# A change to a kernel

A Trainium2 kernel in raw Bass. Each change is traced through the code before it is run; then its result is given, and at the end why.

## The inputs

From the reference program:

~~~python
kernel_name = 'mk_xattn_ffn_d2_seqx_r4_6cc0a0'
~~~

The reference program's inputs, by name, type and shape:

~~~text
x: float32 [4, 512, 256]
ctx_768: float32 [4, 1024, 192]
L0_xattn_w_q: float32 [256, 1024]
L0_xattn_w_k: float32 [192, 1024]
L0_xattn_w_v: float32 [192, 1024]
L0_xattn_w_o: float32 [1024, 256]
L0_xattn_b_o: float32 [256]
L0_ffn_gate_weight: float32 [32, 256]
L0_ffn_e_score_correction_bias: float32 [32]
L0_ffn_experts_gate_up: float32 [32, 256, 256]
L0_ffn_experts_down: float32 [32, 256, 128]
L0_ffn_shared_gate_w: float32 [256, 256]
L0_ffn_shared_up_w: float32 [256, 256]
L0_ffn_shared_down_w: float32 [256, 256]
L1_xattn_Wq: float32 [256, 1024]
L1_xattn_Wk: float32 [192, 1024]
L1_xattn_Wv: float32 [192, 1024]
L1_xattn_Wo: float32 [1024, 256]
L1_xattn_bo: float32 [256]
L1_ffn_up: float32 [8, 512, 256]
L1_ffn_gate: float32 [8, 512, 256]
L1_ffn_down: float32 [8, 256, 512]
L1_ffn_router: float32 [8, 256]
L1_ffn_w_up_s: float32 [512, 256]
L1_ffn_w_gate_s: float32 [512, 256]
L1_ffn_w_down_s: float32 [256, 512]
~~~

## The kernel

This version passes the check below. Parts that the changes do not touch are left out, as marked.

~~~python
import concourse.bass as bass
from concourse import mybir
from contextlib import ExitStack
F32 = mybir.dt.float32
F32R = mybir.dt.float32r
I32 = mybir.dt.int32
ALU = mybir.AluOpType
ACT = mybir.ActivationFunctionType
AX = mybir.AxisListType
ds = bass.ds
P = 128
BATCH, SEQ, DIM = 4, 512, 256
SKV, CTXD = 1024, 192
HEADS, DH = 16, 64
TOK = BATCH * SEQ
NT = TOK // P
KD = DIM // P
HP = HEADS // 2
QT = SEQ // P
KVT = SKV // P
WCOL = (KD + 4) * P
MCOL = 2 * KD * P + DIM
BANK = 512
BLK = TOK // BANK
SCALE = DH ** -0.5
ORDER = ["K0", "P6", 0, 1, "K1", 2, "P7", 3, "V0", 4, "Q", 5, "V1", 6, 7, "V2", "V3"]
LATE = 2
EPS = 1e-5
LAYERS = [
    dict(experts=32, per=1, shared=2, groups=8, top_groups=4, top=6, scale=2.5),
    dict(experts=8, per=4, shared=4, groups=0, top_groups=0, top=1, scale=1.0),
]
SORTED = LAYERS[1]
TILES = NT + SORTED["experts"] - 1
HID = SORTED["per"] * P
ECOL = 2 * KD * HID + SORTED["per"] * DIM
def build(nc, x, ctx_top, ctx_bot, layer_in, out):
    stack = ExitStack()
    def scope():
        return ExitStack()
    with stack:
        def sb(where, name, shape, dt=F32):
            return where.enter_context(nc.sbuf_tensor(name, shape, dt))
        def sems(where, prefix, names):
            return {n: where.enter_context(nc.semaphore(f"{prefix}_{n}")) for n in names.split()}
        ident = sb(stack, "ident", [P, P])
        ones = sb(stack, "ones", [P, DH])
        xnT_hi = sb(stack, "xnT_hi", [P, KD, TOK], F32R)
        xnT_lo = sb(stack, "xnT_lo", [P, KD, TOK], F32R)
        xres = sb(stack, "xres", [P, NT, DIM])
        ctx_scope = stack.enter_context(scope())
        ctx_hi = sb(ctx_scope, "ctx_hi", [P, BATCH * SKV], F32R)
        ctx_lo = sb(ctx_scope, "ctx_lo", [P, BATCH * SKV], F32R)
        ctx_hl = sb(ctx_scope, "ctx_hl", [P, BATCH * SKV], F32R)
        sorted_x = nc.dram_tensor("sorted_x", (TILES * P, DIM), F32, kind="Internal").ap()
        sorted_y = nc.dram_tensor("sorted_y", (TILES * P, DIM), F32, kind="Internal").ap()
        psum = stack.enter_context(nc.psum_tensor("psum", [P, 8 * BANK], F32))
        x_tiles = x.rearrange("(t p) d -> p t d", p=P)
        out_tiles = out.rearrange("(t p) d -> p t d", p=P)
        def bank(n, width=BANK):
            return psum[:, n * BANK:n * BANK + width]
        def norm_phase(tag, xres, source=None, keep=None, wipe=None, clear=(), prefetch=None):
            NG = NT // 2
            NCH = 2 * BATCH
            with scope() as s:
                stats = sb(s, tag + "stats", [P, NT, 6])
                mean = sb(s, tag + "mean", [P, NT])
                var = sb(s, tag + "var", [P, NT])
# ... lines 69 to 74 stand in the diff
                    xn, xn_groups = keep[:, :, :].rearrange("p (g i) d -> p g i d", i=2), NG
                if source is not None:
# ... lines 77 to 84 stand in the diff
                        return slice((n % BATCH) * SKV, (n % BATCH + 1) * SKV)
                    def group_bank(g):
                        return bank(g % 2).rearrange("p (k t) -> p k t", k=KD)
                    @block.sync
                    def _(sp):
                        if source is not None:
                            for half in range(2):
                                tiles = slice(half * NG, (half + 1) * NG)
                                sp.dma_start(xres[:, tiles, :], source[:, tiles, :]).then_inc(sem[f"x{half}"], 16)
                            for n in range(NCH):
                                src = ctx_top if n < BATCH else ctx_bot
                                sp.dma_start(stage[:, n, :], src[:, chunk(n)]).then_inc(sem[f"staged{n}"], 16)
                        if prefetch is not None:
                            prefetch(sp)
                        if wipe is not None:
                            sp.wait_ge(sem["zero"], 1)
                            sp.dma_start(wipe.rearrange("(t p) d -> p t d", p=P),
                                         zeros[:, :].unsqueeze(1).broadcast_to([P, wipe.shape[0] // P, DIM])).then_inc(sem["wiped"], 16)
                            sp.wait_ge(sem["wiped"], 16)
                    @block.gpsimd
                    def _(pool):
                        for used in clear:
                            pool.sem_clear(used)
                        if wipe is not None:
                            nc.gpsimd.memset(zeros[:, :], 0.0).then_inc(sem["zero"], 1)
                        if source is not None:
                            nc.gpsimd.memset(ident[:, :], 0.0).then_inc(sem["id"], 1)
                            nc.gpsimd.memset(ones[:, :], 1.0).then_inc(sem["id"], 1)
# ... lines 113 to 144 stand in the diff
                                for k in range(KD):
                                    last = nc.tensor.transpose(group_bank(g)[:, k, t * P:(t + 1) * P],
                                                               xn[:, g % xn_groups, t, k * P:(k + 1) * P], ident[:, :])
                            last.then_inc(sem["tr"], 1)
                    @block.vector
                    def _(dve):
                        for t in range(NT):
                            if source is not None and t % NG == 0:
                                dve.wait_ge(sem[f"x{t // NG}"], 16)
                            nc.vector.bn_stats(stats[:, t, :], xres[:, t, :]).then_inc(sem["stat"], 1)
                        dve.wait_ge(sem["stat"], NT)
                        n = 0
                        def link(ins):
                            nonlocal n
                            n += 1
                            ins.then_inc(sem["batch"], 1)
                            dve.wait_ge(sem["batch"], n)
                        me, se, mo, so = (stats[:, :, i] for i in (1, 2, 4, 5))
                        link(nc.vector.tensor_tensor(mean[:, :], me, mo, ALU.add))
                        link(nc.vector.tensor_scalar(mean[:, :], mean[:, :], 0.5, None, ALU.mult))
                        link(nc.vector.tensor_tensor(dif[:, :], me, mo, ALU.subtract))
                        link(nc.vector.tensor_tensor(dif[:, :], dif[:, :], dif[:, :], ALU.mult))
                        link(nc.vector.tensor_scalar(dif[:, :], dif[:, :], DIM / 4.0, None, ALU.mult))
                        link(nc.vector.tensor_tensor(var[:, :], se, so, ALU.add))
                        link(nc.vector.tensor_tensor(var[:, :], var[:, :], dif[:, :], ALU.add))
                        link(nc.vector.tensor_scalar(var[:, :], var[:, :], 1.0 / DIM, EPS, ALU.mult, ALU.add))
                        dve.wait_ge(sem["sqrt"], 1)
                        link(nc.vector.reciprocal(rstd[:, :], std[:, :]))
                        link(nc.vector.tensor_tensor(dif[:, :], var[:, :], rstd[:, :], ALU.mult))
# ... lines 174 to 187 stand in the diff
                                normalise(g + 1)
                            dve.wait_ge(sem["hi"], g + 1)
# ... lines 190 to 200 stand in the diff
            with scope() as s:
                raw = sb(s, tag + "raw", [P, WCOL])
                w_split = sb(s, tag + "w_split", [P, 2, WCOL], F32R)
                w_hi, w_lo = w_split[:, 0, :], w_split[:, 1, :]
                wo_sb = sb(s, tag + "wo", [P, DIM])
                k_hl = sb(s, tag + "k_hl", [P, 2, 2, SKV], F32R)
                k_hs = sb(s, tag + "k_hs", [P, 2, 2, SKV], F32R)
                q_hh = sb(s, tag + "q_hh", [P, 2, 2, SEQ], F32R)
                q_lm = sb(s, tag + "q_lm", [P, 2, 2, SEQ], F32R)
                v = sb(s, tag + "v", [P, 2, KVT, P])
                probs = sb(s, tag + "probs", [P, 2, KVT, SEQ])
                psums = sb(s, tag + "psums", [P, 2, SEQ])
                row_max = sb(s, tag + "row_max", [P, QT, P])
                inv = sb(s, tag + "inv", [P, SEQ])
                o_sb = inv
                out_sb = sb(s, tag + "out_sb", [P, 2, 2 * DIM])
                bias_sb = inv[:, 0:DIM]
                sem = attention_sems
                with nc.Block() as block:
                    O, TOTAL = bank(4), bank(5)
                    PIECES = ["K0", "K1", "V0", "Q", "V1", "V2", "V3"]
                    RING = dict(K0=7, K1=6, V0=7, Q=6, V1=7, V2=6, V3=7, OUT0=6, OUT1=7, MT=6)
                    NP = len(PIECES)
                    VALUES = ["V0", "V1", "V2", "V3"]
                    NV = len(VALUES)
                    LOWS = ["K0", "K1", "Q"]
                    HEAD = [slice(0, DH), slice(DH, P)]
                    def slot(n):
                        return psum[:, (n % 2) * 2 * BANK:(n % 2) * 2 * BANK + 2 * BANK]
                    def halves(piece):
                        return bank(RING[piece]).rearrange("p (n w d) -> p n w d", n=2, w=2)
                    WQ = [slice(k * P, (k + 1) * P) for k in range(KD)]
                    WK = [slice((KD + k) * P, (KD + k + 1) * P) for k in range(2)]
                    WV = [slice((KD + 2 + k) * P, (KD + 3 + k) * P) for k in range(2)]
                    def half_of(piece):
                        n = int(piece[1])
                        return slice(n * BANK, (n + 1) * BANK)
                    def run(eng, segment):
                        segment(0, 0, first=True)
                        with eng.Fori(0, HP - 1) as hp:
                            for b in range(1, BATCH + 1):
                                segment(hp, b)
                        for b in range(1, BATCH):
                            segment(HP - 1, b, ahead=b < BATCH - 1)
                    @block.sync
                    def _(sp):
                        sp.dma_start(raw[:, :], weights[0, :, :]).then_inc(sem["raw"], 16)
                        sp.dma_start(bias_sb, bias.partition_broadcast(P)).then_inc(sem["bias"], 16)
                        sp.dma_start(wo_sb[:, :], wo[0, :, :]).then_inc(sem["wo"], 16)
                        with sp.Fori(0, HP - 1) as hp:
                            sp.wait_ge(sem["wlo"], hp + 1)
                            sp.dma_start(raw[:, :], weights[ds(hp + 1, 1), :, :].rearrange("a p c -> (a p) c"))\
                                .then_inc(sem["raw"], 16)
                            sp.wait_ge(sem["out"], hp * (2 * BATCH) + 2 * BATCH)
                            sp.dma_start(wo_sb[:, :], wo[ds(hp + 1, 1), :, :].rearrange("a p c -> (a p) c"))\
                                .then_inc(sem["wo"], 16)
                    @block.gpsimd
                    def _(pool):
                        for par in range(2):
                            for h in range(2):
                                nc.gpsimd.memset(k_hs[DH:DH + 1, par, h, :].bitcast(F32), 1.0).then_inc(sem["one"], 1)
                        pool.wait_ge(sem["one"], 4)
                        nc.gpsimd.memset(row_max[:, :, :], 0.0).then_inc(sem["one"], 1)
                        pool.wait_ge(sem["one"], 5)
                        pool.wait_ge(sem["bias"], 16)
                        for t in range(NT):
                            nc.gpsimd.tensor_tensor(xres[:, t, :], xres[:, t, :], bias_sb, ALU.add).then_inc(sem["biased"], 1)
                        def accumulate(hp, b):
                            i = hp * BATCH
                            n = 0
                            for kv in range(1, KVT):
                                for h in range(2):
                                    pool.wait_ge(sem["exp"], i * 8 + (8 * b + 2 * (kv // 2) + h + 1))
                                    if kv > 1:
                                        pool.wait_ge(sem["acc"], i * (2 * KVT - 2) + ((2 * KVT - 2) * b + n - 1))
                                    a = probs[:, h, 0, :] if kv == 1 else psums[:, h, :]
                                    nc.gpsimd.tensor_tensor(psums[:, h, :], a, probs[:, h, kv, :], ALU.add).then_inc(sem["acc"], 1)
                                    n += 1
                        def add_output(hp, b):
                            o = hp * (2 * BATCH)
                            for half in range(2):
                                t = (b % BATCH) * QT + 2 * half
                                rows = xres[:, t:t + 2, :].rearrange("p t d -> p (t d)")
# ... lines 284 to 295 left out
                    def _(act):
# ... lines 297 to 299 left out
                        def evacuate(piece, hp, b):
# ... lines 301 to 308 left out
                            if piece in ("K0", "K1"):
                                for h in range(2):
                                    last = nc.scalar.activation(k_hl[0:DH, par, h, half_of(piece)], src[HEAD[h], :], ACT.Copy)
                            else:
                                for h in range(2):
                                    last = nc.scalar.activation(q_hh[0:DH, par, h, :], src[HEAD[h], :], ACT.Copy)
                            last.then_inc(sem["hi"], 1)
                        def max_rows(hp, b):
                            i, par = hp * BATCH, b % 2
                            act.wait_ge(sem["mt"], i + (b + 1))
                            for h in range(2):
                                nc.scalar.activation(q_lm[DH:DH + 1, par, h, :], bank(RING["MT"])[32 * h:32 * h + 1, :],
                                                     ACT.Copy, scale=-1.0).then_inc(sem["mrow"], 1)
                        def exps(hp, b, p):
                            i, h, kp = hp * BATCH, p % 2, p // 2
                            act.wait_ge(sem["qk"], i * 8 + (8 * b + p + 1))
                            nc.scalar.activation(probs[:, h, 2 * kp:2 * kp + 2, :],
                                                 slot(p).rearrange("p (n q) -> p n q", n=2), ACT.Exp, scale=SCALE)\
# ... lines 327 to 354 left out
                    def _(dve):
                        dve.sem_inc(sem["norm"], 1)
                        dve.sem_inc(sem["inv"], 1)
                        def split_weights(hp):
                            dve.wait_ge(sem["whi"], hp + 1)
                            nc.vector.tensor_tensor(w_lo, raw[:, :], w_hi, ALU.subtract).then_inc(sem["wlo"], 1)
                        def low_parts(piece, hp, b):
                            i, par = hp * BATCH, b % 2
                            src = bank(RING[piece])
                            dve.wait_ge(sem["hi"], i * 3 + (3 * b + LOWS.index(piece) + 1))
                            for h in range(2):
                                if piece == "Q":
                                    nc.vector.tensor_tensor(q_lm[0:DH, par, h, :], src[HEAD[h], :],
                                                            q_hh[0:DH, par, h, :], ALU.subtract)
                                    last = nc.vector.tensor_copy(q_hh[DH:P, par, h, :], q_hh[0:DH, par, h, :])
                                else:
                                    cols = half_of(piece)
                                    nc.vector.tensor_tensor(k_hl[DH:P, par, h, cols], src[HEAD[h], :],
                                                            k_hl[0:DH, par, h, cols], ALU.subtract)
                                    last = nc.vector.tensor_copy(k_hs[0:DH, par, h, cols], k_hl[0:DH, par, h, cols])
                            last.then_inc(sem["lo"], 1)
# ... lines 376 to 389 left out
                        def normalise(hp, b):
                            i = hp * BATCH
                            dve.wait_ge(sem["inv"], i + (b + 2))
                            dve.wait_ge(sem["pv"], i + (b + 1))
                            nc.vector.tensor_tensor(o_sb[:, :], O, inv[:, :], ALU.mult).then_inc(sem["norm"], 1)
                        def leave(piece, hp, b):
                            (values if piece in VALUES else low_parts)(piece, hp, b)
                        def segment(hp, b, first=False, ahead=True):
                            if not first:
                                invert(hp, b - 1)
                            for piece in PIECES:
                                if ahead:
                                    leave(piece, hp, b + 1)
                                if piece == "Q" and not first:
                                    normalise(hp, b - 1)
# ... lines 405 to 416 left out
                        normalise(HP - 1, BATCH - 1)
                    @block.tensor
                    def _(pe):
# ... lines 420 to 423 left out
                        def project(piece, hp, b, first=False):
                            i, batch = hp * BATCH, b % BATCH
                            dst = bank(RING[piece])
                            if piece in ("K0", "K1"):
                                if piece == "K0":
                                    if batch == 0:
# ... lines 430 to 436 left out
                                cols = slice(batch * SKV + half_of(piece).start, batch * SKV + half_of(piece).stop)
                                last = split_product(dst, [(w_hi[:, WK[0]], ctx_hi[:, cols]), (w_hi[:, WK[0]], ctx_lo[:, cols]),
                                                           (w_lo[:, WK[0]], ctx_hi[:, cols]), (w_hi[:, WK[1]], ctx_hl[:, cols]),
                                                           (w_lo[:, WK[1]], ctx_hl[:, cols])])
                            elif piece == "Q":
                                pe.wait_ge(sem["lo"], i * 3 + (3 * b + 2))
                                rows = slice(batch * SEQ, (batch + 1) * SEQ)
# ... lines 444 to 448 left out
                            else:
                                if piece == "V0":
                                    pe.wait_ge(sem["lo"], i * 3 + (3 * b + 1))
                                elif piece == "V2":
                                    pe.wait_ge(sem["lo"], i * 3 + (3 * b + 3))
                                else:
                                    pe.wait_ge(sem["v"], i * NV + (NV * b + (1 if piece == "V1" else 2)))
                                for n in range(2):
                                    col = batch * SKV + (2 * VALUES.index(piece) + n) * P
                                    keys = slice(col, col + P)
                                    both = dst[:, n * 2 * P:(n + 1) * 2 * P].rearrange("p (w d) -> p w d", w=2)
                                    nc.tensor.matmul(both, ctx_hi[:, keys], w_split[:, :, WV[0]], start=True, stop=False)
                                    nc.tensor.matmul(both, ctx_hl[:, keys], w_split[:, :, WV[1]], start=False, stop=False)
                                    last = nc.tensor.matmul(both[:, 0, :], ctx_lo[:, keys], w_hi[:, WV[0]], start=False, stop=True)
                            last.then_inc(sem["proj"], 1)
                        def score(hp, b, t, first=False):
                            i, par, h, qt = hp * BATCH, b % 2, t % 2, t // 2
                            if t == 0:
                                pe.wait_ge(sem["lo"], i * 3 + (3 * b + 3))
# ... lines 468 to 482 left out
                        def qk(hp, b, p):
# ... lines 484 to 490 left out
                            for n in range(2):
                                keys = slice((2 * kp + n) * P, (2 * kp + n + 1) * P)
                                dst = slot(p)[:, n * BANK:(n + 1) * BANK]
                                nc.tensor.matmul(dst, k_hl[:, par, h, keys], q_hh[:, par, h, :], start=True, stop=False)
                                last = nc.tensor.matmul(dst, k_hs[0:DH + 1, par, h, keys], q_lm[0:DH + 1, par, h, :],
# ... lines 496 to 553 left out
                        pe.wait_ge(sem["one"], 5)
# ... lines 555 to 564 left out
        route_sems = sems(stack, "r", "rt pad hi lo logits copied turned scores step bias const picked counted")
        def route_phase(tag, cfg, router, bias, weights_of, place=None, prefetch=None):
            E, per = cfg["experts"], cfg["per"]
            G = cfg["groups"]
            with scope() as s:
# ... lines 570 to 581 left out
                if place is not None:
                    slot_of, expert_of = place
                    earlier = sb(s, tag + "earlier", [P, P])
# ... lines 585 to 591 left out
                with nc.Block() as block:
                    @block.sync
                    def _(sp):
                        sp.dma_start(rt[:, :, :], router).then_inc(sem["rt"], 16)
                        if prefetch is not None:
                            prefetch(sp)
                        if G:
                            sp.dma_start(bias_sb[:, :], bias.partition_broadcast(P)).then_inc(sem["bias"], 16)
                    @block.gpsimd
                    def _(pool):
                        for part in (rt_hi, rt_lo):
                            nc.gpsimd.memset(part[:, :, :].bitcast(F32), 0.0).then_inc(sem["pad"], 1)
                        if place is not None:
# ... lines 605 to 609 left out
                    def _(act):
                        act.wait_ge(sem["rt"], 16)
                        act.wait_ge(sem["pad"], 2)
                        nc.scalar.activation(rt_hi[:, :, 0:E], rt[:, :, :], ACT.Copy).then_inc(sem["hi"], 1)
# ... lines 614 to 620 left out
                    def _(pe):
                        pe.wait_ge(sem["lo"], 1)
                        for blk in range(BLK):
                            rows = slice(blk * BANK, (blk + 1) * BANK)
# ... lines 625 to 636 left out
                        if place is not None:
# ... lines 638 to 644 left out
                    def _(dve):
                        dve.wait_ge(sem["hi"], 1)
                        nc.vector.tensor_tensor(rt_lo[:, :, 0:E], rt[:, :, :], rt_hi[:, :, 0:E], ALU.subtract).then_inc(sem["lo"], 1)
                        n = 0
                        def link(ins):
                            nonlocal n
                            n += 1
                            ins.then_inc(sem["step"], 1)
                            dve.wait_ge(sem["step"], n)
# ... lines 654 to 657 left out
                        def pick(v, k, n, eq, gt, sel, start):
# ... lines 659 to 667 left out
                            link(nc.vector.tensor_scalar(need[:, :], need[:, :], -1.0, float(k), ALU.mult, ALU.add))
                            link(nc.vector.tensor_tensor_scan(flat(sel[:, :, :]), flat(start[:, :, :]), flat(eq[:, :, :]), 0.0,
                                                              ALU.mult, ALU.add))
                            link(nc.vector.tensor_tensor(sel[:, :, :], sel[:, :, :], wide(need[:, :], n), ALU.is_le))
                            link(nc.vector.tensor_tensor(eq[:, :, :], eq[:, :, :], sel[:, :, :], ALU.mult))
                            link(nc.vector.tensor_tensor(sel[:, :, :], gt[:, :, :], eq[:, :, :], ALU.add))
                        def sort_tokens():
                            nc.vector.memset(start[:, :, 0:1], 0.0).then_inc(sem["picked"], 1)
                            link(nc.vector.memset(index[:, :], 1.0))
                            link(nc.vector.tensor_tensor_scan(tile_expert[:, :], index[:, :], index[:, :], 0.0, ALU.mult, ALU.add))
# ... lines 678 to 682 left out
                            link(nc.vector.tensor_tensor_scan(upto[:, :, :].rearrange("p e t -> p (e t)"),
                                                              over[:, :, :].rearrange("p e t -> p (e t)"),
                                                              held[:, :, :].rearrange("p e t -> p (e t)"), 0.0, ALU.mult, ALU.add))
                            link(nc.vector.tensor_scalar(tiles[:, :], upto[:, :, NT - 1], 1.0 / P, None, ALU.mult))
# ... lines 687 to 690 left out
                            link(nc.vector.tensor_tensor_scan(end[:, :], need[:, 0:E], tiles[:, :], 0.0, ALU.mult, ALU.add))
# ... lines 692 to 695 left out
                            link(nc.vector.tensor_tensor(tiles[:, :], end[:, :], tiles[:, :], ALU.subtract))
                            link(nc.vector.tensor_scalar(tiles[:, :], tiles[:, :], float(P), None, ALU.mult))
                            link(nc.vector.tensor_tensor(upto[:, :, :], upto[:, :, :], held[:, :, :], ALU.subtract))
# ... lines 699 to 702 left out
                            link(nc.vector.tensor_tensor(gt[:, :, :], gt[:, :, :], sel[:, :, :], ALU.mult))
# ... lines 704 to 706 left out
                        if G:
                            dve.wait_ge(sem["bias"], 16)
# ... lines 709 to 713 left out
                            link(nc.vector.tensor_tensor(
                                flat(choice[:, :, :]).rearrange("p (g m) -> p g m", m=E // G),
                                flat(choice[:, :, :]).rearrange("p (g m) -> p g m", m=E // G),
                                flat(gsel[:, :, :]).unsqueeze(2).broadcast_to([P, NT * G, E // G]), ALU.mult))
                            pick(choice, cfg["top"], E, eq, gt, sel, start)
                            link(nc.vector.tensor_tensor(sel[:, :, :], sel[:, :, :], scores[:, :, :], ALU.mult))
# ... lines 720 to 722 left out
                            link(nc.vector.tensor_scalar(need[:, :], need[:, :], cfg["scale"], None, ALU.mult))
                            link(nc.vector.tensor_tensor(sel[:, :, :], sel[:, :, :], wide(need[:, :], E), ALU.mult))
# ... lines 725 to 728 left out
                        if place is not None:
                            sort_tokens()
                        for c in range(per if place is None else 0):
                            link(nc.vector.tensor_copy(
                                weights_of[:, first:].rearrange("p (e c t) -> p c t e", c=per, t=NT)[:, c, :, :], sel[:, :, :]))
        expert_sems = sems(stack, "e", "raw0 raw1 whi wlo gu silu mul hhi hlo down fma")
        def expert_phase(tag, chunks, packed, weights_of, xres, dispatch=None):
            with scope() as s:
# ... lines 737 to 749 left out
                with nc.Block() as block:
# ... lines 751 to 766 left out
                    def _(pool):
                        pool.sem_inc(sem["wlo"], 2)
                        with pool.Fori(0, chunks // 2) as j:
                            for par in range(2):
                                pool.wait_ge(sem["whi"], j * 2 + (par + 1))
                                nc.gpsimd.tensor_tensor(w_lo[:, par, :], raw[:, par, :], w_hi[:, par, :], ALU.subtract)\
                                    .then_inc(sem["wlo"], 1)
                        if dispatch is not None:
# ... lines 775 to 800 left out
                    def _(dve):
                        dve.sem_inc(sem["mul"], 2)
                        dve.sem_inc(sem["fma"], 4)
                        def add(j, u):
# ... lines 805 to 807 left out
                            for n in range(TB):
                                t = (u % BLK) * TB + n
                                acc = xres[:, t, :]
                                last = nc.vector.scalar_tensor_tensor(
                                    acc, bank(4 + 2 * (u % 2) + n // 2)[:, (n % 2) * DIM:(n % 2 + 1) * DIM],
                                    weights_of[:, ds(j * (2 * NT) + ((u // BLK) * NT + t), 1)], acc, ALU.mult, ALU.add)
                            last.then_inc(sem["fma"], 1)
                        def unit(j, u):
                            k = j * ROUND
                            dve.wait_ge(sem["silu"], k + (u + 1))
                            nc.vector.tensor_tensor(hid[:, u % 2, :], bank(2 + u % 2), act_g[:, u % 2, :], ALU.mult)\
# ... lines 819 to 822 left out
                            nc.vector.tensor_tensor(hid_lo[:, u % 4, :], hid[:, u % 2, :], hid_hi[:, u % 4, :], ALU.subtract)\
# ... lines 824 to 828 left out
                    def _(pe):
                        pe.sem_inc(sem["down"], 4)
                        def gate_up(j, u):
                            k, par = j * ROUND, (u // BLK) % 2
                            rows = slice((u % BLK) * BANK, (u % BLK + 1) * BANK)
# ... lines 834 to 836 left out
                            for g in range(2):
                                n = 0
                                for kd in range(KD):
                                    w = slice((g * KD + kd) * P, (g * KD + kd + 1) * P)
# ... lines 841 to 845 left out
                        def down(j, u):
                            k, par = j * ROUND, (u // BLK) % 2
                            w = slice(2 * KD * P, MCOL)
                            pe.wait_ge(sem["hlo"], k + (u + 1))
                            pe.wait_ge(sem["fma"], k + (u + 3))
                            for n in range(TB):
                                dst = bank(4 + 2 * (u % 2) + n // 2)[:, (n % 2) * DIM:(n % 2 + 1) * DIM]
                                rows = slice(n * P, (n + 1) * P)
# ... lines 854 to 863 left out
        def sorted_phase(tag, weights, loaded, place, rows, xres, store):
# ... lines 865 to 869 left out
            with scope() as s:
# ... lines 871 to 882 left out
                sem = sems(s, tag, "xs0 xs1 xt xhi xlo ghi glo dhi dlo gu silu mul ht hhi hlo down ycopy y0 y1 sum out")
# ... lines 884 to 886 left out
                with nc.Block() as block:
# ... lines 888 to 900 left out
                    GATE_UP_HALVES = slice(0, GATE_UP // 2), slice(GATE_UP // 2, GATE_UP)
                    DOWN_COLS = slice(GATE_UP, ECOL)
# ... lines 903 to 905 left out
                    def _(sp):
# ... lines 907 to 915 left out
                        for part in range(OUTS):
                            sp.wait_ge(sem["sum"], n * (part + 1))
                            sp.dma_start(store[:, part * n:(part + 1) * n, :], xres[:, part * n:(part + 1) * n, :])\
                                .then_inc(sem["out"], 16)
                            sp.wait_ge(sem["out"], 16 * (part + 1))
                    @block.gpsimd
                    def _(pool):
                        def step(r, u):
                            if there(r, u - 1):
                                w = expert(nc.gpsimd, r, u - 1)
                                pool.wait_ge(sem["dhi"], r * 2 + u)
                                nc.gpsimd.tensor_tensor(down_lo[:, (u - 1) % 2, :], w(DOWN_COLS), down_hi[:, (u - 1) % 2, :],
                                                        ALU.subtract).then_inc(sem["dlo"], 1)
# ... lines 929 to 936 left out
                    def _(act):
                        for par in range(2):
                            act.sem_inc(sem[f"y{par}"], 16)
                        for part in loaded:
                            act.wait_ge(part, 16)
# ... lines 942 to 967 left out
                    def _(dve):
# ... lines 969 to 971 left out
                        def step(r, u):
                            k = r * 2
                            if there(r, u + 1):
                                par = (u + 1) % 2
                                dve.wait_ge(sem["xhi"], k + (u + 2))
                                nc.vector.tensor_tensor(xsT_lo[:, par, :], bank(5, KD * P), xsT_hi[:, par, :], ALU.subtract)\
                                    .then_inc(sem["xlo"], 1)
                                w = expert(nc.vector, r, u + 1)
                                for n, cols in enumerate(GATE_UP_HALVES):
                                    dve.wait_ge(sem["ghi"], r * 4 + (2 * u + 3 + n))
                                    nc.vector.tensor_tensor(gu_lo[:, par, cols], w(cols), gu_hi[:, par, cols], ALU.subtract)\
                                        .then_inc(sem["glo"], 1)
                            if there(r, u):
                                dve.wait_ge(sem["silu"], k + (u + 1))
                                dve.wait_ge(sem["ht"], k + (u + 1))
                                nc.vector.tensor_tensor(hid[:, u % 2, :], bank(2 + u % 2), gated[:, u % 2, :], ALU.mult)\
                                    .then_inc(sem["mul"], 1)
                            if there(r, u - 1):
                                par = (u - 1) % 2
                                dve.wait_ge(sem["hhi"], k + u)
                                nc.vector.tensor_tensor(hidT_lo[:, par, :], bank(4), hidT_hi[:, par, :], ALU.subtract)\
# ... lines 993 to 998 left out
                        for t in range(NT):
                            dve.wait_ge(back[t], 16)
                            nc.vector.tensor_tensor(xres[:, t, :], xres[:, t, :], rows[:, t, :], ALU.add).then_inc(sem["sum"], 1)
                    @block.tensor
                    def _(pe):
                        for n in ("xt", "gu", "ht", "down"):
                            pe.sem_inc(sem[n], 2)
                        def step(r, u):
                            k = r * 2
                            if there(r, u + 1):
# ... lines 1009 to 1011 left out
                                for kd in range(KD):
                                    cols = slice(kd * P, (kd + 1) * P)
                                    last = nc.tensor.transpose(bank(5)[:, cols], xs[:, (u + 1) % 2, cols], ident[:, :])
                                last.then_inc(sem["xt"], 1)
                            if there(r, u):
# ... lines 1017 to 1020 left out
                                for g in range(2):
                                    n = 0
                                    for kd in range(KD):
                                        part = slice(kd * P, (kd + 1) * P)
                                        cols = slice((g * KD + kd) * HID, (g * KD + kd + 1) * HID)
                                        for a, w in ((xsT_hi, gu_hi), (xsT_hi, gu_lo), (xsT_lo, gu_hi)):
                                            last = nc.tensor.matmul(bank(2 * g + par), a[:, par, part], w[:, par, cols],
# ... lines 1028 to 1030 left out
                            if there(r, u - 1):
                                pe.wait_ge(sem["mul"], k + (u + 2))
                                pe.wait_ge(sem["hlo"], k + u)
                                for c in range(per):
                                    cols = slice(c * P, (c + 1) * P)
                                    last = nc.tensor.transpose(bank(4)[:, cols], hid[:, (u - 1) % 2, cols], ident[:, :])
                                last.then_inc(sem["ht"], 1)
                            if there(r, u - 2):
# ... lines 1039 to 1043 left out
                                for c in range(per):
                                    part, cols = slice(c * P, (c + 1) * P), slice(c * DIM, (c + 1) * DIM)
                                    for a, w in ((hidT_hi, down_hi), (hidT_hi, down_lo), (hidT_lo, down_hi)):
                                        last = nc.tensor.matmul(bank(6 + par, DIM), a[:, par, part], w[:, par, cols],
# ... lines 1048 to 1053 left out
        norm_phase("n_", xres, x_tiles)
        attention_phase("L0a_", w["attention"], w["out"], w["out_bias"], xres)
        norm_phase("L0n_", xres, wipe=sorted_x, clear=attention_sems.values())
        with scope() as s:
# ... lines 1058 to 1060 left out
            expert_phase("L0e_", chunks, w["experts"], weights_of, xres)
        w = layer_in[1]
        cfg = LAYERS[1]
        norm_phase("L1i_", xres, clear=[*route_sems.values(), *expert_sems.values()])
        attention_phase("L1a_", w["attention"], w["out"], w["out_bias"], xres)
        ctx_scope.close()
        with scope() as s:
# ... lines 1068 to 1072 left out
            parts = slice(0, 5), slice(5, cfg["experts"])
# ... lines 1074 to 1076 left out
            norm_phase("L1n_", xres, keep=rows, prefetch=load(0))
            route_phase("L1r_", cfg, w["router"], None, weights_of, place, prefetch=load(1))
            expert_phase("L1e_", cfg["shared"], w["experts"], weights_of, xres, (rows, place[0]))
            sorted_phase("L1s_", weights, loaded, place, rows, xres, out_tiles)
def kernel(**inputs):
# ... lines 1082 to 1085 left out
    def pairs(wq, wk, wv):
        out = []
        for hp in range(HP):
            c = slice(hp * P, (hp + 1) * P)
# ... lines 1090 to 1094 left out
    def chunk(gate, up, down):
        cols = [m[:, k * P:(k + 1) * P].T for m in (gate, up) for k in range(KD)]
        return np.concatenate(cols + [down.T], axis=1)
# ... lines 1098 to 1100 left out
    packed0 = [chunk(a["L0_ffn_shared_gate_w"][c * H:(c + 1) * H], a["L0_ffn_shared_up_w"][c * H:(c + 1) * H],
                     a["L0_ffn_shared_down_w"][:, c * H:(c + 1) * H]) for c in range(LAYERS[0]["shared"])]
    packed0 += [chunk(gu[:H], gu[H:], dn) for gu, dn in zip(a["L0_ffn_experts_gate_up"], a["L0_ffn_experts_down"])]
    packed1 = [chunk(a["L1_ffn_w_gate_s"][c * H:(c + 1) * H], a["L1_ffn_w_up_s"][c * H:(c + 1) * H],
# ... lines 1105 to 1133 left out
~~~

## The check

Each version is built for the chip and then run in the instruction-level simulator with its race detector on. The run must end, and the outputs must be finite and agree with the reference within bounds. A version can fail by a data race, a semaphore race, a deadlock, NaN or inf, wrong values, a read of memory that it has not written, or a refusal by the build. The simulator fills memory that was never written with NaN and refuses most reads of bytes that still belong to an earlier tile.

## Change 1, to the kernel above

~~~diff
--- before.py
+++ after.py
@@ -69,6 +69,7 @@
                 dif = sb(s, tag + "dif", [P, NT])
                 std = sb(s, tag + "std", [P, NT])
                 rstd = sb(s, tag + "rstd", [P, NT])
+                shift = sb(s, tag + "shift", [P, NT])
                 if keep is None:
                     xn, xn_groups = sb(s, tag + "xn", [P, 2, 2, DIM]), 2
                 else:
@@ -77,8 +78,8 @@
                     stage = sb(s, tag + "stage", [P, NCH, SKV])
                 if wipe is not None:
                     zeros = sb(s, tag + "zeros", [P, DIM])
-                sem = sems(s, tag, "stat batch sqrt xn tr hi lo"
-                           + (" x0 x1 id chi clo_top clo_rest " + " ".join(f"staged{n}" for n in range(NCH)) if source is not None else "")
+                sem = sems(s, tag, "stat batch sqrt xn_even xn_odd tr hi lo"
+                           + (" x0 x1 id chi clo " + " ".join(f"staged{n}" for n in range(NCH)) if source is not None else "")
                            + (" zero wiped" if wipe is not None else ""))
                 with nc.Block() as block:
                     def chunk(n):
@@ -113,32 +114,47 @@
                             pool.wait_ge(sem["id"], 2)
                             nc.gpsimd.affine_select(out=ident[:, :], in_=ident[:, :], compare_op=ALU.not_equal, fill=1.0, base=0,
                                                     pattern=[[-1, P]], channel_multiplier=1).then_inc(sem["id"], 1)
-                            for n in range(BATCH):
+                            for n in range(NCH):
                                 pool.wait_ge(sem["chi"], n + 1)
-                                nc.gpsimd.tensor_tensor(ctx_lo[:, chunk(n)], stage[:, n, :], ctx_hi[:, chunk(n)], ALU.subtract)\
-                                    .then_inc(sem["clo_top"], 1)
+                                if n == BATCH:
+                                    pool.wait_ge(sem["clo"], n)
+                                part, hi, lo = (slice(0, P), ctx_hi, ctx_lo) if n < BATCH else (slice(DH, P), ctx_hl, ctx_hl)
+                                nc.gpsimd.tensor_tensor(lo[part, chunk(n)], stage[part, n, :], hi[part, chunk(n)], ALU.subtract)\
+                                    .then_inc(sem["clo"], 1)
                     @block.scalar
                     def _(act):
                         def context(n):
                             act.wait_ge(sem[f"staged{n}"], 16)
                             dst = ctx_hi if n < BATCH else ctx_hl
                             nc.scalar.activation(dst[:, chunk(n)], stage[:, n, :], ACT.Copy).then_inc(sem["chi"], 1)
-                        for n in range(BATCH if source is not None else 0):
+                        def normalise(g):
+                            t = 2 * g + 1
+                            if g >= xn_groups:
+                                act.wait_ge(sem["tr"], g - 1)
+                            nc.scalar.activation(xn[:, g % xn_groups, 1, :], xres[:, t, :], ACT.Identity,
+                                                 bias=shift[:, t:t + 1], scale=rstd[:, t:t + 1]).then_inc(sem["xn_odd"], 1)
+                        early = 2 if source is not None else 0
+                        for n in range(early):
                             context(n)
                         act.wait_ge(sem["batch"], 8)
                         nc.scalar.activation(std[:, :], var[:, :], ACT.Sqrt).then_inc(sem["sqrt"], 1)
+                        act.wait_ge(sem["batch"], 14)
+                        normalise(0)
                         for g in range(NG):
+                            if g + 1 < NG:
+                                normalise(g + 1)
                             act.wait_ge(sem["tr"], g + 1)
                             nc.scalar.activation(xnT_hi[:, :, 2 * g * P:2 * (g + 1) * P], group_bank(g), ACT.Copy)\
                                 .then_inc(sem["hi"], 1)
-                        for n in range(BATCH, NCH if source is not None else BATCH):
-                            context(n)
+                            if source is not None and early + g < NCH:
+                                context(early + g)
                     @block.tensor
                     def _(pe):
                         if source is not None:
                             pe.wait_ge(sem["id"], 3)
                         for g in range(NG):
-                            pe.wait_ge(sem["xn"], g + 1)
+                            pe.wait_ge(sem["xn_even"], g + 1)
+                            pe.wait_ge(sem["xn_odd"], g + 1)
                             if g >= 2:
                                 pe.wait_ge(sem["lo"], g - 1)
                             for t in range(2):
@@ -174,14 +190,13 @@
                         link(nc.vector.tensor_tensor(dif[:, :], dif[:, :], rstd[:, :], ALU.mult))
                         link(nc.vector.tensor_scalar(dif[:, :], dif[:, :], -0.5, 1.5, ALU.mult, ALU.add))
                         link(nc.vector.tensor_tensor(rstd[:, :], rstd[:, :], dif[:, :], ALU.mult))
+                        link(nc.vector.scalar_tensor_tensor(shift[:, :], mean[:, :], -1.0, rstd[:, :], ALU.mult, ALU.mult))
                         def normalise(g):
                             if g >= xn_groups:
                                 dve.wait_ge(sem["tr"], g - 1)
-                            for i in range(2):
-                                t = 2 * g + i
-                                last = nc.vector.tensor_scalar(xn[:, g % xn_groups, i, :], xres[:, t, :], mean[:, t:t + 1],
-                                                               rstd[:, t:t + 1], ALU.subtract, ALU.mult)
-                            last.then_inc(sem["xn"], 1)
+                            t = 2 * g
+                            nc.vector.tensor_scalar(xn[:, g % xn_groups, 0, :], xres[:, t, :], mean[:, t:t + 1],
+                                                    rstd[:, t:t + 1], ALU.subtract, ALU.mult).then_inc(sem["xn_even"], 1)
                         normalise(0)
                         for g in range(NG):
                             if g + 1 < NG:
@@ -190,11 +205,6 @@
                             cols = slice(2 * g * P, 2 * (g + 1) * P)
                             nc.vector.tensor_tensor(xnT_lo[:, :, cols], group_bank(g), xnT_hi[:, :, cols], ALU.subtract)\
                                 .then_inc(sem["lo"], 1)
-                        if source is not None:
-                            for n in range(BATCH, NCH):
-                                dve.wait_ge(sem["chi"], n + 1)
-                                nc.vector.tensor_tensor(ctx_hl[DH:P, chunk(n)], stage[DH:P, n, :], ctx_hl[DH:P, chunk(n)],
-                                                        ALU.subtract).then_inc(sem["clo_rest"], 1)
         attention_sems = sems(stack, "a", "raw wo bias biased whi wlo one proj hi lo vh v score max mt mrow qk exp acc "
                                           "total inv pv norm out ocopy added")
         def attention_phase(tag, weights, wo, bias, xres):
~~~

### Trace

**Step 1. The diff, hunk by hunk.**
- Allocation: a new `shift` of `[P, NT]` in SBUF, scoped to the phase.
- Semaphores: `xn` becomes `xn_even` and `xn_odd`; `clo_top` and `clo_rest` become one `clo`.
- Pool: the context loop runs over `NCH` = 8 chunks rather than 4. Chunks 4 to 7 work in place on partitions 64:128 of `ctx_hl`.
- ScalarE: only two contexts run before the square root. A new `normalise(g)` writes the odd tile of `xn`, and the other contexts are spread over the group loop.
- TensorE: it waits on `xn_even` and `xn_odd`.
- VectorE: one more link computes `shift`. `normalise` writes the even tile only, and the final `ctx_hl` subtraction loop is gone.

Constants: TOK = 2048, NT = 16, NG = 8, NCH = 8, BATCH = 4.

**Step 2. Space and semaphore count.** `shift` is 16 × 4 = 64 bytes per partition, which is small growth. In the first phase the semaphores were 7 + 6 + 8 = 21 and are now 8 + 5 + 8 = 21. The other norm phases gain one. The three long-lived sets hold about 50 in all, far from 256.

**Step 3. Is `batch` 14 the right count?** The links in order are: mean 1 and 2; `dif` 3, 4, 5; `var` 6, 7, 8; then the wait on `sqrt`; reciprocal 9; `dif` = `var`·`rstd` 10; `dif`·`rstd` 11; the -0.5/1.5 line 12; `rstd` 13; `shift` 14. So `act.wait_ge(sem["batch"], 14)` is met by completion of the `shift` write, and the final `rstd` landed at 13. The wait for 8 still precedes Sqrt: VectorE holds at `dve.wait_ge(sem["sqrt"], 1)` with the count at 8. Only VectorE increments `batch`, one completed link at a time, so no other increment can meet either wait.

**Step 4. The new VectorE link.** `scalar_tensor_tensor(shift, mean, -1.0, rstd, mult, mult)` gives -mean·rstd. Its inputs `mean` (link 2) and `rstd` (link 13) were both awaited by `dve.wait_ge(sem["batch"], n)`. Both SBUF inputs start at partition 0, hence in one quadrant. Nothing later writes `rstd`, `shift` or `mean`, so reads by ScalarE and VectorE together conflict with nothing.

**Step 5. Is the ScalarE affine legal, and is the value right?** `ACT.Identity` takes `bias=shift[:, t:t+1]` and `scale=rstd[:, t:t+1]`. The Trainium skill, on ScalarE's activation LUTs, gives `func(scale * in + bias)` with each of the two as an immediate or a per-partition `[128,1]` pointer. The result is x·rstd - mean·rstd, equal to the old (x - mean)·rstd up to fp32 rounding. The output is F32 SBUF, as before. Rounding could in principle flip a near-tied routing choice, but the size is that of ordinary fp32 error.

**Step 6. Does ScalarE read `xres` before it has arrived?** ScalarE never waits on `x0` or `x1` itself. VectorE does, at t = 0 and t = 8, before its `bn_stats`; it then waits for `stat` 16 and produces the links. Reaching `batch` 14 therefore carries both DMA completions to ScalarE.

**Step 7. Slots of `xn` with two groups.**
- g = 0 and 1 write slots 0 and 1 with no wait.
- g = 2 writes slot 0 after `tr` ≥ 1, the completion of group 0's transposes.
- g = 5 writes slot 1 after `tr` ≥ 4, which covers group 3.
- g = 7 writes slot 1 after `tr` ≥ 6, which covers group 5.

Both engines use the same wait, `g - 1`. VectorE writes sub-tile 0 and ScalarE sub-tile 1, so the writers are disjoint. TensorE reads both sub-tiles after `xn_even` ≥ g + 1 and `xn_odd` ≥ g + 1. Each of those semaphores has one producer, so one engine's increment cannot stand in for the other's. With `keep`, `xn_groups` is 8 and no slot is reused; the view `(g i)` with i = 2 matches t = 2g + i, so `rows` is filled completely.

**Step 8. Can the three engines block each other?** ScalarE issues `normalise(0)`, then at g = 0 `normalise(1)` with no wait, then waits for `tr` 1. VectorE likewise issues its groups 0 and 1 before waiting for `hi` 1. TensorE can do groups 0 and 1 with no `lo` wait. ScalarE then gives `hi` 1 and VectorE `lo` 1.

Middle trip g = 3: both engines issue `normalise(4)` after `tr` ≥ 3, already reached. TensorE's group 3 needs both counts at 4, given in trip 2, and `lo` ≥ 2 from trip 1. ScalarE waits for `tr` 4, then `hi` 4 and `lo` 4 follow. Trip 7 has no further `normalise`; `tr` 8, `hi` 8 and `lo` 8 finish it. No cycle appears.

**Step 9. Contexts.** `early` is 2, so chunks 0 and 1 come first. Then `early + g < NCH` gives chunks 2 to 7 in trips 0 to 5, and nothing in trips 6 and 7. All eight are produced in order, each after its own `staged{n}`. The SP queue issues those DMAs without depending on ScalarE in this phase. Without `source`, `early` is 0 and the guard skips the call, so absent semaphores are never named.

**Step 10. Pool's larger loop.** For n = 0 to 3 it computes `ctx_lo` = stage - `ctx_hi`. For n = 4 the wait on `clo` 4 is met by its own four completed subtractions. Then `ctx_hl[64:128, chunk]` = stage - `ctx_hl[64:128, chunk]`, the very expression VectorE had. Could Pool read before ScalarE's write? `pool.wait_ge(sem["chi"], n + 1)` counts ScalarE contexts in issue order, and ScalarE is strict FIFO by the Trainium skill's TensorE page. ScalarE itself waited for `staged{n}`, so the stage bytes are covered too. The four chunks of `ctx_hl` are distinct, and no later ScalarE write returns to them.

The operands are all SBUF, so GpSimd may access them. Partitions 64:128 line up on both inputs and the output, and the exact in-place form keeps each core on its own partitions. The removed VectorE loop carried only the `chi` waits, which Pool now carries.

Does Pool's longer tail block TensorE? `ident` is issued before the loop and raises `id` to 3 on completion, so no.

**Step 11. PSUM.** ScalarE's new operations touch SBUF only. `group_bank(g)` still passes from TensorE to ScalarE by `tr`, to VectorE by `hi`, and back by `lo` ≥ g - 1 at g ≥ 2. These waits are unchanged.

**Step 12. End of the block.** The last Pool increments of `clo` have no waiter before the Block ends, the same situation as the last `lo` increments. The attention phase opens a new Block before reading `ctx_hl`; the mechanism at the Block's end is not printed, and no printed line suggests that it treats Pool differently.

**Step 13. Weighing.** No fault was found. The riskiest access is ScalarE's write of `xn`'s odd tile with its reads of `shift` and `rstd`. It is closed by `act.wait_ge(sem["batch"], 14)`, by the `tr` wait, and by TensorE's wait on `xn_odd`. The forecast is that this version passes.

Verdict before the run: it passes the check (chance of passing: 92 in 100).

### Result

The version passed the check.

## Why change 1 passed

A near version failed with a data race:

~~~text
RaceCondition: Serialization hazard (Pool instruction with Q7 core 4 reading SBUF partitions 64-79 then Pool instruction with Q7 core 0 reading SBUF partitions 64-79): the earlier instruction is Pool instruction #12 and engine Pool is only synchronized with Pool instructions through #8 when the current instruction issues; two Q7 cores both reading, or both writing, the same 16 SBUF partitions at the same time can corrupt data and hang the Pool engine (seen on trn2 hardware). Make the Pool engine wait for the earlier instruction's completion before it issues the current one.
Earlier instruction:
[cut]
~~~

From that version to this one:

~~~diff
--- before.py
+++ after.py
@@ -117,4 +117,6 @@
                             for n in range(NCH):
                                 pool.wait_ge(sem["chi"], n + 1)
+                                if n == BATCH:
+                                    pool.wait_ge(sem["clo"], n)
                                 part, hi, lo = (slice(0, P), ctx_hi, ctx_lo) if n < BATCH else (slice(DH, P), ctx_hl, ctx_hl)
                                 nc.gpsimd.tensor_tensor(lo[part, chunk(n)], stage[part, n, :], hi[part, chunk(n)], ALU.subtract)\
~~~

The riskiest place is Pool's step from n = 3 to n = 4. The operands change from `slice(0, P)` to `slice(DH, P)`, so the start partition moves from 0 to 64. Cores are counted from the start partition: partitions 64-79 are read by core 4 at n = 3 and by core 0 at n = 4. Two cores reading the same 16 partitions at once is the hazard, although the two instructions read different chunks of `stage`.

The only other wait there, `pool.wait_ge(sem["chi"], n + 1)`, counts ScalarE's copies and says nothing about Pool's own earlier instruction. The near version had only that wait. Its message names core 4, then core 0, on partitions 64-79; Pool instruction #12 is likely the n = 3 subtraction, followed by the one at n = 4.

In this version `if n == BATCH:` with `pool.wait_ge(sem["clo"], n)` requires 4. Exactly four subtractions precede it, each adding 1 on completion, so all must be finished. From n = 4 to 7 every operand starts at 64 and the core map stays fixed, so one wait is enough. The hazard rule is the message's. That consecutive Pool instructions are no barrier between cores also stands in the Trainium skill, under GPSIMD instruction dispatch.

On a chip. No chip run of this version is shown, and a pass in the simulator leaves that open.

The trace in hindsight. The forecast was right. The deciding step is 10: it counted that `clo` 4 "is met by its own four completed subtractions", the wait on which the result hangs. It took that as a check that the wait can be met, and did not say what the wait prevents: its core remark, "keeps each core on its own partitions", holds inside one instruction and leaves out that the map moves when the start goes from 0 to 64. Step 13 therefore named ScalarE's odd tile as the riskiest access. Step 12 rested on the unprinted mechanism at the Block's end; the pass settles that doubt for the check. It also settles step 5's doubt about rounding, for the inputs used.

To carry over. When consecutive Pool compute instructions change their start partition, work out which core serves each 16 partitions before and after, and look for a Pool wait on the earlier instructions' completion at the change, even where they touch different bytes.
